# A change to a kernel

A Trainium2 kernel in raw Bass. Each change is traced through the code before it is run; then its result is given, and at the end why.

## The inputs

The reference program's inputs, by name, type and shape:

~~~text
x: float32 [64, 128, 128]
ctx_1024: float32 [64, 120, 128]
L0_xattn_Wq: float32 [128, 128]
L0_xattn_bq: float32 [128]
L0_xattn_Wk: float32 [128, 128]
L0_xattn_bk: float32 [128]
L0_xattn_Wv: float32 [128, 128]
L0_xattn_bv: float32 [128]
L0_ffn_router_w: float32 [8, 128]
L0_ffn_actor_w1: float32 [50, 128]
L0_ffn_actor_b1: float32 [50]
L0_ffn_actor_w2: float32 [6, 50]
L0_ffn_actor_b2: float32 [6]
L0_ffn_gate_w: float32 [8, 336, 128]
L0_ffn_up_w: float32 [8, 336, 128]
L0_ffn_down_w: float32 [8, 128, 336]
~~~

## The kernel

This version passes the check below. Parts that the changes do not touch are left out, as marked.

~~~python
from contextlib import ExitStack
import numpy as np
import concourse.bass as bass
from concourse import mybir
F32 = mybir.dt.float32
F16 = mybir.dt.float16
U32 = mybir.dt.uint32
ALU = mybir.AluOpType
ACT = mybir.ActivationFunctionType
AX = mybir.AxisListType
P = 128
BATCHES, CTX = 64, 120
BB = 4
NT = BB * P
NC = BB * CTX
BLOCKS = BATCHES // BB
EXPERTS, HIDDEN = 8, 336
ROWS = P // EXPERTS
TILES = HIDDEN // ROWS
ACTOR, KMAX = 50, 6
EPS = 1e-5
GELU_C, GELU_A = 0.7978845608028654, 0.044715
SCALE = float(P) ** -0.5
G_BANKS, U_BANKS = 2, 3
RING, HRING = 3, 6
DOWN_LAG = 4
PAIR = 2 * TILES
W_TOP = 256.0
H_SCALE = 2.0 ** -7
S_SCALE = 256.0
ROUTE_STEPS = 16
PART = TILES // 3
WEIGHT_PARTS = ((0, 0), (1, 0), (0, 1), (1, 1), (0, 2), (1, 2), (2, 0), (2, 1), (2, 2))
GATE_UP_PARTS = 6
HI_PARTS_OF_SLOT = {BLOCKS - 2: (0, 1), BLOCKS - 1: (1, 2), BLOCKS: (2, 8), BLOCKS + 2: (8, 9)}
MAGNITUDES_OF_SLOT = {(0, 0): (0, 2), (0, 1): (2, 3), (1, 0): (3, 4), (1, 1): (4, 6), (2, 1): (6, 7),
                      (3, 0): (7, 8), (3, 1): (8, 9)}
LO_PARTS_OF_TILE = {4: 7, 9: 8}
def program(nc, x, ctx_t, consts, consts16, gate_t, up_t, down_t, out):
# ... lines 40 to 42 left out
    with ExitStack() as stack:
        def sb(name, shape, dt=F32):
            return stack.enter_context(nc.sbuf_tensor(name, shape, dt))
        def sem(name):
            return stack.enter_context(nc.semaphore(name))
        bank = [stack.enter_context(nc.psum_tensor(f"bank{k}", [P, 512], F32)) for k in range(8)]
        consts_sb = sb("consts_sb", [P, consts.shape[1]])
        start = 0
        def const(width, rows=P):
            nonlocal start
            start += width
            return consts_sb[0:rows, start - width:start]
# ... lines 55 to 62 left out
        sel_sb = consts16_sb[0:2 * EXPERTS, P:]
        bq_scaled = sb("bq_scaled", [P, 1])
        eps_sb = sb("eps_sb", [P, BB])
        neg_half = sb("neg_half", [P, BB])
        work = sb("work", [P, 2 * TILES * P])
        raw = [work[:, 0:TILES * P], work[:, TILES * P:], sb("raw_down", [P, TILES * P])[:]]
        w_hi = [sb(f"{n}_hi", [P, TILES * P], F16) for n in ("gate", "up", "down")]
        w_lo = [sb(f"{n}_lo", [P, TILES * P], F16) for n in ("gate", "up", "down")]
        w_abs = sb("w_abs", [P, 3, 3])
        w_top = sb("w_top", [P, 3, 3])
        w_max = sb("w_max", [P, 3])
        w_pow = sb("w_pow", [P, 3])
        w_inv = sb("w_inv", [P, 3])
        w_mul = sb("w_mul", [P, 3])
        silu_scale = sb("silu_scale", [P, 1])
        h_scale = sb("h_scale", [P, 1])
        y_scale = sb("y_scale", [P, 2])
        x2_all = sb("x2_all", [P, BLOCKS, BB, P])
        xn_hi = sb("xn_hi", [P, BLOCKS, NT], F16)
        xn_lo = sb("xn_lo", [P, BLOCKS, NT], F16)
        route_exp = sb("route_exp", [P, BLOCKS, BB, EXPERTS])
        actor_log = sb("actor_log", [P, BLOCKS, BB, KMAX])
        x_in = [sb(f"x_in{k}", [P, BB, P]) for k in range(2)]
        ctx_in = [sb(f"ctx_in{k}", [P, NC]) for k in range(2)]
        stats1 = sb("stats1", [P, BB, 6])
        mv1 = [sb(f"mv1_{k}", [P, BB, 2]) for k in range(2)]
        ve1 = sb("ve1", [P, BB])
        rstd1 = sb("rstd1", [P, BB])
        xn_nat = [sb(f"xn_nat{k}", [P, BB, P]) for k in range(2)]
        xn_t = sb("xn_t", [P, NT])
        q_t = sb("q_t", [P, NT])
        k_t = sb("k_t", [P, NC])
        v_sb = [sb(f"v_sb{k}", [CTX, BB * P]) for k in range(2)]
        neg_max = [sb(f"neg_max{k}", [P, BB]) for k in range(2)]
        probs = sb("probs", [P, BB, CTX])
        sums = [sb(f"sums{k}", [P, BB]) for k in range(2)]
        inv_sum = sb("inv_sum", [P, BB])
        probs_t = sb("probs_t", [CTX, BB * P])
        stats2 = sb("stats2", [P, BB, 6])
        mv2 = [sb(f"mv2_{k}", [P, BB, 2]) for k in range(2)]
        ve2 = sb("ve2", [P, BB])
        rstd2 = [sb(f"rstd2_{k}", [P, BB]) for k in range(2)]
        xn2_nat = [sb(f"xn2_nat{k}", [P, BB, P]) for k in range(2)]
        xn2_t = sb("xn2_t", [P, NT])
        route_max = sb("route_max", [P, BB])
        a_sb = [sb(f"a_sb{k}", [ACTOR, NT]) for k in range(2)]
        shared = [sb(f"shared{k}", [P, NT]) for k in range(5)]
        a_sq, a_poly, a_arg, a_tanh, a_gelu2 = (buf[0:ACTOR, :] for buf in shared)
        al_raw = sb("al_raw", [P, BB, KMAX])
        silu, weighted, hid = ([work[:, (r * RING + k) * NT:(r * RING + k + 1) * NT] for k in range(RING)]
                               for r in range(3))
        hid_hi = [sb(f"hid_hi{k}", [P, NT], F16) for k in range(HRING)]
        hid_lo = [sb(f"hid_lo{k}", [P, NT], F16) for k in range(HRING)]
        p_sum = sb("p_sum", [P, BB])
        p_inv = sb("p_inv", [P, BB])
        prob = sb("prob", [P, BB, EXPERTS])
        al_max = sb("al_max", [P, BB])
        al_less = sb("al_less", [P, BB, KMAX])
        al_cand = sb("al_cand", [P, BB, KMAX])
        k_less1 = sb("k_less1", [P, BB])
        beats = sb("beats", [P, BB, EXPERTS, EXPERTS])
        ties = sb("ties", [P, BB, EXPERTS, EXPERTS])
        ties_lo = sb("ties_lo", [P, BB, EXPERTS, EXPERTS])
        ahead = sb("ahead", [P, BB, EXPERTS, EXPERTS])
        rank = sb("rank", [P, BB, EXPERTS])
        chosen = sb("chosen", [P, BB, EXPERTS])
        score = sb("score", [P, BB, EXPERTS])
        score16 = sb("score16", [P, BB, 2 * EXPERTS], F16)
        score_t = sb("score_t", [2 * EXPERTS, NT], F16)
        score_bc = [shared[k][:] for k in range(2)]
        y_sb = shared[2][:]
        out_sb = [shared[3 + k][:].rearrange("p (b d) -> p b d", b=BB) for k in range(2)]
        consts_in = sem("consts_in")
        weights_in = [sem(f"weights_in{n}") for n in range(9)]
        x_loaded = [sem(f"x_loaded{k}") for k in range(2)]
        ctx_loaded = [sem(f"ctx_loaded{k}") for k in range(2)]
        consts16_in = sem("consts16_in")
        setup_act = sem("setup_act")
        setup_pool = sem("setup_pool")
        w_stat = sem("w_stat")
        w_all = sem("w_all")
        w_chain = sem("w_chain")
        w_hi_done = sem("w_hi_done")
        w_lo_done = sem("w_lo_done")
        ln1_stats, ln1_mv, ln1_ve, ln1_rstd, xn_ready, xb_ready = (
            sem(n) for n in ("ln1_stats", "ln1_mv", "ln1_ve", "ln1_rstd", "xn_ready", "xb_ready"))
        t1_done, xnt_ready, kp_done, kt_ready, vp_done, v_ready, qp_done, qt_ready = (
            sem(n) for n in ("t1_done", "xnt_ready", "kp_done", "kt_ready", "vp_done", "v_ready", "qp_done",
                             "qt_ready"))
        e_done, max_ready, exp_done, pt_done, ptt_ready, o_done, inv_ready, x2_ready = (
            sem(n) for n in ("e_done", "max_ready", "exp_done", "pt_done", "ptt_ready", "o_done", "inv_ready",
                             "x2_ready"))
        ln2_stats, ln2_mv, ln2_ve, ln2_rstd, xn2_ready, t2_done, xn2t_ready, hi_ready, lo_ready = (
            sem(n) for n in ("ln2_stats", "ln2_mv", "ln2_ve", "ln2_rstd", "xn2_ready", "t2_done", "xn2t_ready",
                             "hi_ready", "lo_ready"))
        ah_done, a_ready, sq_ready, poly_ready, arg_ready, tanh_ready, gelu_ready, al_done, al_add, al_ready = (
            sem(n) for n in ("ah_done", "a_ready", "sq_ready", "poly_ready", "arg_ready", "tanh_ready",
                             "gelu_ready", "al_done", "al_add", "al_ready"))
        r_done, rmax_ready, rsub_ready, rexp_ready = (
            sem(n) for n in ("r_done", "rmax_ready", "rsub_ready", "rexp_ready"))
        gate_done, up_done, silu_ready, weighted_ready, hid_ready, hid_hi_ready, hid_lo_ready, down_done = (
            sem(n) for n in ("gate_done", "up_done", "silu_ready", "weighted_ready", "hid_ready", "hid_hi_ready",
                             "hid_lo_ready", "down_done"))
        route_step, st_done, st_ready, bc_done, bc_ready, y_ready, yt_done, out_ready = (
            sem(n) for n in ("route_step", "st_done", "st_ready", "bc_done", "bc_ready", "y_ready", "yt_done",
                             "out_ready"))
        stored = [sem(f"stored{k}") for k in range(2)]
        def wait(eng, s, value):
            if not isinstance(value, int) or value > 0:
                eng.wait_ge(s, value)
        def live(slot, lag):
            return not isinstance(slot, int) or 0 <= slot - lag < BLOCKS
        def weight_part(n):
            k, c = WEIGHT_PARTS[n]
            return k, slice(c * PART * P, (c + 1) * PART * P)
        def slots(eng, body):
            for s in range(-1, 4):
                body(s, s % 2)
            with eng.Fori(2, BLOCKS // 2 - 1) as i:
                body(2 * i, 0)
                body(2 * i + 1, 1)
            for s in range(BLOCKS - 2, BLOCKS + 4):
                body(s, s % 2)
        block = stack.enter_context(nc.Block())
        @block.sync
        def _(sp):
            def loads(b, par):
                wait(sp, xb_ready, b - 1)
                wait(sp, xn_ready, b - 1)
                sp.dma_start(x_in[par][:], x_blocks[b]).then_inc(x_loaded[par], 16)
                wait(sp, vp_done, b - 1)
                sp.dma_start(ctx_in[par][:], ctx_blocks[b]).then_inc(ctx_loaded[par], 16)
# ... lines 195 to 212 left out
        def _(pe):
            mm = nc.tensor.matmul
            def upto(s, lag):
                return min(s - lag + 1, BLOCKS) if isinstance(s, int) else s - lag + 1
            def actor_logits(t, to_bank):
                pe.wait_ge(gelu_ready, t + 1)
                for b in range(BB):
                    last = mm(to_bank[:, b * KMAX:(b + 1) * KMAX], a_gelu2[:, b * P:(b + 1) * P], w2_sb,
                              start=True, stop=True)
                last.then_inc(al_done, 1)
            def router(s):
                pe.wait_ge(xn2t_ready, s - 2)
                wait(pe, kt_ready, upto(s, 0))
                if not live(s, 0):
                    pe.wait_ge(rsub_ready, s - 3)
                for b in range(BB):
                    last = mm(bank[1][:, NC + b * EXPERTS:NC + (b + 1) * EXPERTS], xn2_t[:, b * P:(b + 1) * P],
                              router_t, start=True, stop=True)
                last.then_inc(r_done, 1)
            def actor_hidden(s):
                pe.wait_ge(xn2t_ready, s - 2)
                wait(pe, a_ready, s - 3)
                mm(bank[7][0:ACTOR, :], w1_t, xn2_t[:], start=True, stop=True).then_inc(ah_done, 1)
            def slot(s, par):
                if live(s, 1):
                    pe.wait_ge(qt_ready, s)
                    wait(pe, exp_done, BB * (s - 1))
                    for b in range(BB):
                        last = mm(bank[4][:, b * CTX:(b + 1) * CTX], q_t[:, b * P:(b + 1) * P],
                                  k_t[:, b * CTX:(b + 1) * CTX], start=True, stop=True)
                    last.then_inc(e_done, 1)
                if live(s, 2):
                    pe.wait_ge(ptt_ready, s - 1)
                    pe.wait_ge(v_ready, s - 1)
                    wait(pe, x2_ready, s - 2)
                    for b in range(BB):
                        last = mm(bank[6][:, b * P:(b + 1) * P], probs_t[:, b * P:(b + 1) * P],
                                  v_sb[par][:, b * P:(b + 1) * P], start=True, stop=True)
                    last.then_inc(o_done, 1)
                if live(s, 0):
                    pe.wait_ge(xn_ready, s + 1)
                    wait(pe, xn2t_ready, s - 3)
                    for b in range(BB):
                        last = nc.tensor.transpose(bank[0][:, b * P:(b + 1) * P], xn_nat[par][:, b, :], ident_sb)
                    last.then_inc(t1_done, 1)
                    pe.wait_ge(ctx_loaded[par], 8 * (s - par) + 16)
                    wait(pe, kt_ready, s)
                    wait(pe, rsub_ready, s - 3)
                    mm(bank[1][:, 0:NC], wk_t, ctx_in[par][:], start=True, stop=True).then_inc(kp_done, 1)
                    wait(pe, v_ready, s)
                    for b in range(BB):
                        last = mm(bank[2][0:CTX, b * P:(b + 1) * P], ctx_in[par][:, b * CTX:(b + 1) * CTX], wv_t,
                                  start=True, stop=True)
                    last.then_inc(vp_done, 1)
                if live(s, 3):
                    pe.wait_ge(xn2_ready, s - 2)
                    wait(pe, xnt_ready, upto(s, 0))
                    for b in range(BB):
                        last = nc.tensor.transpose(bank[0][:, b * P:(b + 1) * P], xn2_nat[1 - par][:, b, :], ident_sb)
                    last.then_inc(t2_done, 1)
                if live(s, 0):
                    pe.wait_ge(xnt_ready, s + 1)
                    wait(pe, qt_ready, s)
                    wait(pe, al_add, s - 4)
                    mm(bank[3][:], wq_t, xn_t[:], start=True, stop=True).then_inc(qp_done, 1)
                if live(s, 1):
                    pe.wait_ge(exp_done, BB * s)
                    wait(pe, ptt_ready, s - 1)
                    for b in range(BB):
                        last = nc.tensor.transpose(bank[5][0:CTX, b * P:(b + 1) * P], probs[:, b, :], ident_sb)
                    last.then_inc(pt_done, 1)
                if live(s, 3):
                    if live(s, 0):
                        router(s)
                        actor_hidden(s)
                    else:
                        actor_hidden(s)
                        router(s)
                if live(s, 4) and live(s, 2):
                    wait(pe, qt_ready, upto(s, 0))
                    actor_logits(s - 4, bank[3])
            pe.wait_ge(consts_in, 16)
            slots(pe, slot)
            def score_transposes(t):
                pe.wait_ge(route_step, ROUTE_STEPS * (t + 1))
                wait(pe, out_ready, t - 2)
                for b in range(BB):
                    last = nc.tensor.transpose(bank[7][0:2 * EXPERTS, :].bitcast(F16)[:, b * P:(b + 1) * P],
                                               score16[:, b, :], ident16_sb)
                last.then_inc(st_done, 1)
            def score_broadcast(t):
                pe.wait_ge(st_ready, t + 1)
                mm(bank[7][:], sel_sb, score_t[:], start=True, stop=True).then_inc(bc_done, 1)
            def result_transposes(t):
                pe.wait_ge(y_ready, t + 1)
                wait(pe, bc_ready, t + 3 if not isinstance(t, int) else min(t + 3, BLOCKS))
                for b in range(BB):
                    last = nc.tensor.transpose(bank[7][:, b * P:(b + 1) * P], y_sb[:, b * P:(b + 1) * P], ident_sb)
                last.then_inc(yt_done, 1)
            def split_product(dst, w, tile, hi, lo, start, stop):
                cols = slice(tile * P, (tile + 1) * P)
                mm(dst, w_hi[w][:, cols], lo, start=start, stop=False)
                mm(dst, w_lo[w][:, cols], hi, start=False, stop=False)
                return mm(dst, w_hi[w][:, cols], hi, start=False, stop=stop)
            def down(i, p):
                j, par = p % TILES, (p // TILES) % 2
                tile = PAIR * i + p
                pe.wait_ge(hid_lo_ready, tile + 1)
                if j == 0:
                    wait(pe, y_ready, 2 * i + par - 1)
                split_product(bank[5 + par][:], 2, j, hid_hi[p % HRING][:], hid_lo[p % HRING][:],
                              j == 0, j == TILES - 1).then_inc(down_done, 1)
            def pair(i, first):
                for p in range(PAIR):
# ... lines 327 to 357 left out
                    if j == 18 and not (first and par == 0):
                        result_transposes(t - 1)
            pe.wait_ge(lo_ready, BLOCKS)
            pe.wait_ge(hi_ready, BLOCKS)
            pe.wait_ge(al_ready, BLOCKS - 2)
            pe.wait_ge(rsub_ready, BLOCKS)
            pe.wait_ge(x2_ready, BLOCKS)
            pe.wait_ge(a_ready, BLOCKS)
            pe.wait_ge(consts16_in, 16)
            score_transposes(0)
            pair(0, True)
            with pe.Fori(1, BLOCKS // 2 - 1) as i:
                pair(i, False)
            pair(BLOCKS // 2 - 1, False)
            for p in range(PAIR - DOWN_LAG, PAIR):
                down(BLOCKS // 2 - 1, p)
            result_transposes(BLOCKS - 1)
        @block.scalar
        def _(act):
            af = nc.scalar.activation
            def weight_high(n):
                k, cols = weight_part(n)
                act.wait_ge(w_chain, 5)
                af(w_hi[k][:, cols], raw[k][:, cols], ACT.Copy, scale=w_mul[:, k:k + 1]).then_inc(w_hi_done, 1)
            def tanh(t):
                act.wait_ge(arg_ready, t + 1)
                wait(act, gelu_ready, t)
                af(a_tanh, a_arg, ACT.Tanh, scale=GELU_C).then_inc(tanh_ready, 1)
            def slot(s, par):
                if live(s, 0):
                    act.wait_ge(t1_done, s + 1)
                    wait(act, qp_done, s)
                    af(xn_t[:], bank[0][:], ACT.Copy).then_inc(xnt_ready, 1)
                if live(s, 1):
                    pe_prev = 1 - par
                    act.wait_ge(max_ready, s)
                    wait(act, pt_done, s - 1)
                    wait(act, inv_ready, s - 2)
                    for b in range(BB):
                        af(probs[:, b, :], bank[4][:, b * CTX:(b + 1) * CTX], ACT.Exp, bias=neg_max[pe_prev][:, b:b + 1],
                           accum_out=sums[pe_prev][:, b:b + 1]).then_inc(exp_done, 1)
                if live(s, 0):
                    act.wait_ge(kp_done, s + 1)
                    wait(act, e_done, s)
                    af(k_t[:], bank[1][:, 0:NC], ACT.Identity, bias=bk_col).then_inc(kt_ready, 1)
                if live(s, 3):
                    act.wait_ge(t2_done, s - 2)
                    wait(act, ah_done, s - 3)
                    wait(act, hi_ready, s - 3)
                    wait(act, lo_ready, s - 3)
                    af(xn2_t[:], bank[0][:], ACT.Copy).then_inc(xn2t_ready, 1)
                if live(s, 4) and live(s, 3):
                    tanh(s - 4)
                if live(s, 0):
                    act.wait_ge(qp_done, s + 1)
                    af(q_t[:], bank[3][:], ACT.Identity, bias=bq_scaled[:], scale=SCALE).then_inc(qt_ready, 1)
                if live(s, 4):
                    act.wait_ge(rsub_ready, s - 3)
                    af(route_exp[:, s - 4, :, :], route_exp[:, s - 4, :, :], ACT.Exp).then_inc(rexp_ready, 1)
                if live(s, 1):
                    act.wait_ge(pt_done, s)
                    wait(act, o_done, s - 1)
                    af(probs_t[:], bank[5][0:CTX, :], ACT.Copy).then_inc(ptt_ready, 1)
                if live(s, 3):
                    act.wait_ge(ah_done, s - 2)
                    wait(act, gelu_ready, s - 4)
                    af(a_sb[1 - par][:], bank[7][0:ACTOR, :], ACT.Identity, bias=b1_col)\
                        .then_inc(a_ready, 1)
                    act.wait_ge(a_ready, s - 2)
                    wait(act, poly_ready, s - 3)
                    af(a_sq, a_sb[1 - par][:], ACT.Square, scale=GELU_A ** 0.5).then_inc(sq_ready, 1)
                if isinstance(s, int):
                    for n in range(*HI_PARTS_OF_SLOT.get(s, (0, 0))):
                        weight_high(n)
            def score_copy(t):
                act.wait_ge(st_done, t + 1)
                wait(act, bc_done, t)
                af(score_t[:], bank[7][0:2 * EXPERTS, :].bitcast(F16)[:, 0:NT], ACT.Copy).then_inc(st_ready, 1)
            def score_spread(t, par):
                act.wait_ge(bc_done, t + 1)
                wait(act, weighted_ready, TILES * (t - 1))
                af(score_bc[par], bank[7][:], ACT.Copy, scale=1.0 / S_SCALE).then_inc(bc_ready, 1)
            def result_copy(t, par):
                act.wait_ge(down_done, TILES * (t + 1))
                wait(act, yt_done, t)
                af(y_sb, bank[5 + par][:], ACT.Copy, scale=y_scale[:, 1:2]).then_inc(y_ready, 1)
            def high_part(i, p):
                tile = PAIR * i + p
                act.wait_ge(hid_ready, tile + 1)
                wait(act, down_done, tile - HRING + 1)
                af(hid_hi[p % HRING][:], hid[p % RING], ACT.Copy).then_inc(hid_hi_ready, 1)
            def pair(i, first):
                for p in range(PAIR):
# ... lines 451 to 454 left out
                    wait(act, weighted_ready, tile - RING + 1)
                    af(silu[p % RING], bank[p % G_BANKS][:], ACT.Silu, scale=silu_scale[:]).then_inc(silu_ready, 1)
                    if p >= 2 or not first:
                        high_part(i, p - 2)
# ... lines 459 to 466 left out
            act.wait_ge(consts_in, 16)
            af(bq_scaled[:], bq_col, ACT.Copy, scale=SCALE).then_inc(setup_act, 1)
            act.wait_ge(setup_act, 1)
            nc.scalar.preload_act_table(ACT.Exp)
# ... lines 471 to 485 left out
        def _(pool):
            g = nc.gpsimd
            g.memset(eps_sb[:], EPS).then_inc(setup_pool, 1)
            g.memset(neg_half[:], -0.5).then_inc(setup_pool, 1)
            pool.wait_ge(setup_pool, 2)
            pool.wait_ge(consts_in, 16)
            def slot(s, par):
                nxt = 1 - par
                if live(s, 4):
                    pool.wait_ge(sq_ready, s - 3)
                    wait(pool, arg_ready, s - 4)
                    g.tensor_tensor(a_poly, a_sq, a_sb[par][:], ALU.mult).then_inc(poly_ready, 1)
                    pool.wait_ge(poly_ready, s - 3)
                    wait(pool, tanh_ready, s - 4)
                    g.tensor_tensor(a_arg, a_poly, a_sb[par][:], ALU.add).then_inc(arg_ready, 1)
                if live(s, 0):
                    g.tensor_tensor(x2_all[:, s, :, :], x_in[par][:],
                                    bv_sb.unsqueeze(1).broadcast_to([P, BB, P]), ALU.add).then_inc(xb_ready, 1)
                if live(s, -1):
                    pool.wait_ge(ln1_mv, s + 2)
                    wait(pool, ln1_rstd, s + 1)
                    g.tensor_tensor(ve1[:], mv1[nxt][:, :, 1], eps_sb[:], ALU.add).then_inc(ln1_ve, 1)
                    pool.wait_ge(ln1_ve, s + 2)
                    wait(pool, xn_ready, s + 1)
                    g.tensor_tensor(rstd1[:], ve1[:], neg_half[:], ALU.pow).then_inc(ln1_rstd, 1)
                if live(s, 2):
                    pool.wait_ge(ln2_mv, s - 1)
                    wait(pool, ln2_rstd, s - 2)
                    g.tensor_tensor(ve2[:], mv2[par][:, :, 1], eps_sb[:], ALU.add).then_inc(ln2_ve, 1)
                    pool.wait_ge(ln2_ve, s - 1)
                    wait(pool, xn2_ready, s - 3)
                    g.tensor_tensor(rstd2[par][:], ve2[:], neg_half[:], ALU.pow).then_inc(ln2_rstd, 1)
                if live(s, 3):
                    pool.wait_ge(hi_ready, s - 2)
                    g.tensor_tensor(xn_lo[:, s - 3, :], xn2_t[:], xn_hi[:, s - 3, :], ALU.subtract).then_inc(lo_ready, 1)
                if isinstance(s, int) and s == 3:
                    pool.wait_ge(w_stat, 9)
                    g.partition_all_reduce(w_top[:].rearrange("p k c -> p (k c)"), w_abs[:].rearrange("p k c -> p (k c)"), P,
                                            bass.bass_isa.ReduceOp.max).then_inc(w_all, 1)
            slots(pool, slot)
            with pool.Fori(0, BLOCKS // 2) as i:
                for p in range(PAIR):
                    par, j = divmod(p, TILES)
                    tile = PAIR * i + p
                    if j == 0:
                        pool.wait_ge(bc_ready, 2 * i + par + 1)
                    pool.wait_ge(silu_ready, tile + 1)
                    pool.wait_ge(up_done, tile + 1)
                    g.tensor_tensor(weighted[p % RING], silu[p % RING], score_bc[par], ALU.mult)\
                        .then_inc(weighted_ready, 1)
        @block.vector
        def _(dve):
            v = nc.vector
            def weight_magnitude(n):
                k, c = divmod(n, 3)
                dve.wait_ge(weights_in[n], 16)
                v.tensor_reduce(w_abs[:, k, c:c + 1], raw[k][:, c * PART * P:(c + 1) * PART * P], AX.X, ALU.max,
                                apply_absolute_value=True).then_inc(w_stat, 1)
            def weight_magnitudes(s, place):
                if isinstance(s, int):
                    for n in range(*MAGNITUDES_OF_SLOT.get((s, place), (0, 0))):
                        weight_magnitude(n)
            def weight_scales():
# ... lines 549 to 553 left out
                v.tensor_scalar(w_pow[:].bitcast(U32), w_pow[:].bitcast(U32), 0x7F800000, None, ALU.bitwise_and)\
                    .then_inc(w_chain, 1)
                dve.wait_ge(w_chain, 3)
                v.reciprocal(w_inv[:], w_pow[:]).then_inc(w_chain, 1)
                dve.wait_ge(w_chain, 4)
                v.tensor_scalar(w_mul[:], w_inv[:], W_TOP / 2, None, ALU.mult).then_inc(w_chain, 1)
                v.tensor_scalar(silu_scale[:], w_pow[:, 0:1], 2 / W_TOP, None, ALU.mult)
                v.tensor_scalar(h_scale[:], w_inv[:, 0:1], H_SCALE / 2, None, ALU.mult)
                v.tensor_tensor(y_scale[:, 0:1], w_pow[:, 0:1], w_pow[:, 1:2], ALU.mult).then_inc(w_chain, 1)
                dve.wait_ge(w_chain, 6)
                v.tensor_scalar(y_scale[:, 1:2], y_scale[:, 0:1], w_pow[:, 2:3], 8.0 / (W_TOP * W_TOP * H_SCALE),
                                ALU.mult, ALU.mult).then_inc(w_chain, 1)
            def weight_low(n):
                k, cols = weight_part(n)
                dve.wait_ge(w_hi_done, n + 1)
                v.scalar_tensor_tensor(w_lo[k][:, cols], raw[k][:, cols], w_mul[:, k:k + 1], w_hi[k][:, cols],
                                       ALU.mult, ALU.subtract).then_inc(w_lo_done, 1)
            def row_max(t, p):
                dve.wait_ge(e_done, t + 1)
                wait(dve, exp_done, BB * (t - 1))
                v.tensor_reduce(neg_max[p][:], bank[4][:, 0:NC].rearrange("p (b n) -> p b n", b=BB), AX.X,
                                ALU.max, negate=True).then_inc(max_ready, 1)
            def norm2(t, p):
                dve.wait_ge(ln2_rstd, t + 1)
                wait(dve, t2_done, t - 1)
                for b in range(BB):
                    last = v.tensor_scalar(xn2_nat[p][:, b, :], x2_all[:, t, b, :], mv2[p][:, b, 0:1],
                                           rstd2[p][:, b:b + 1], ALU.subtract, ALU.mult)
                last.then_inc(xn2_ready, 1)
            def residual(t, p):
                wait(dve, x2_ready, t)
                v.reciprocal(inv_sum[:], sums[p][:]).then_inc(inv_ready, 1)
                dve.wait_ge(o_done, t + 1)
                dve.wait_ge(xb_ready, t + 1)
                dve.wait_ge(inv_ready, t + 1)
                for b in range(BB):
                    last = v.scalar_tensor_tensor(x2_all[:, t, b, :], bank[6][:, b * P:(b + 1) * P],
                                                  inv_sum[:, b:b + 1], x2_all[:, t, b, :], ALU.mult, ALU.add)
                last.then_inc(x2_ready, 1)
            def stats_1(t, p):
                wait(dve, ln1_mv, t)
                dve.wait_ge(x_loaded[p], 8 * (t - p) + 16)
                for b in range(BB):
                    last = v.bn_stats(stats1[:, b, :], x_in[p][:, b, :])
                last.then_inc(ln1_stats, 1)
                dve.wait_ge(ln1_stats, t + 1)
                wait(dve, xn_ready, t - 1)
            def aggregate_1(t, p):
                for b in range(BB):
                    last = v.bn_aggr(mv1[p][:, b, :], stats1[:, b, :])
                last.then_inc(ln1_mv, 1)
            def norm1(t, p):
                dve.wait_ge(ln1_rstd, t + 1)
                wait(dve, t1_done, t - 1)
                for b in range(BB):
                    last = v.tensor_scalar(xn_nat[p][:, b, :], x_in[p][:, b, :], mv1[p][:, b, 0:1],
                                           rstd1[:, b:b + 1], ALU.subtract, ALU.mult)
                last.then_inc(xn_ready, 1)
            def stats_2_waits(t):
                dve.wait_ge(x2_ready, t + 1)
                wait(dve, ln2_mv, t)
            def stats_2(t):
                for b in range(BB):
                    last = v.bn_stats(stats2[:, b, :], x2_all[:, t, b, :])
                last.then_inc(ln2_stats, 1)
                dve.wait_ge(ln2_stats, t + 1)
                wait(dve, xn2_ready, t - 1)
            def aggregate_2(t, p):
                for b in range(BB):
                    last = v.bn_aggr(mv2[p][:, b, :], stats2[:, b, :])
                last.then_inc(ln2_mv, 1)
            def values(t, p):
                dve.wait_ge(vp_done, t + 1)
                wait(dve, o_done, t - 1)
                v.tensor_copy(v_sb[p][:], bank[2][0:CTX, :]).then_inc(v_ready, 1)
            def gelu(t, p):
                dve.wait_ge(tanh_ready, t + 1)
                wait(dve, al_done, t)
                v.scalar_tensor_tensor(a_gelu2, a_tanh, 1.0, a_sb[p][:], ALU.add, ALU.mult).then_inc(gelu_ready, 1)
            def actor_logits(t, of_bank):
                dve.wait_ge(al_done, t + 1)
                wait(dve, al_ready, t)
                v.scalar_tensor_tensor(al_raw[:], of_bank[:, 0:BB * KMAX].rearrange("p (b k) -> p b k", b=BB), 0.5,
                                       b2_sb.unsqueeze(1).broadcast_to([P, BB, KMAX]), ALU.mult, ALU.add)\
                    .then_inc(al_add, 1)
                dve.wait_ge(al_add, t + 1)
                v.tensor_scalar(actor_log[:, t, :, :], al_raw[:], -30.0, 30.0, ALU.max, ALU.min).then_inc(al_ready, 1)
            router_logits = bank[1][:, NC:NC + BB * EXPERTS].rearrange("p (b e) -> p b e", b=BB)
            def router_max(t):
                dve.wait_ge(r_done, t + 1)
                wait(dve, rsub_ready, t)
                v.tensor_reduce(route_max[:], router_logits, AX.X, ALU.max).then_inc(rmax_ready, 1)
            def router_less_max(t):
                dve.wait_ge(rmax_ready, t + 1)
                v.tensor_tensor(route_exp[:, t, :, :], router_logits,
                                route_max[:].unsqueeze(2).broadcast_to([P, BB, EXPERTS]), ALU.subtract)\
                    .then_inc(rsub_ready, 1)
            def high(t):
                dve.wait_ge(xn2t_ready, t + 1)
                v.tensor_copy(xn_hi[:, t, :], xn2_t[:]).then_inc(hi_ready, 1)
            def slot(s, par):
                nxt = 1 - par
                if isinstance(s, int) and s >= BLOCKS:
                    return
                if live(s, 1):
                    row_max(s - 1, nxt)
                if live(s, 3):
                    norm2(s - 3, nxt)
                if live(s, 2):
                    residual(s - 2, par)
                if live(s, -1):
                    stats_1(s + 1, nxt)
                if live(s, 2):
                    stats_2_waits(s - 2)
                weight_magnitudes(s, 0)
                if live(s, 0):
                    values(s, par)
                if live(s, -1):
                    aggregate_1(s + 1, nxt)
                if live(s, 4):
                    gelu(s - 4, par)
                if live(s, 2):
                    stats_2(s - 2)
                if live(s, 3):
                    router_max(s - 3)
                if live(s, 2):
                    aggregate_2(s - 2, par)
                if live(s, 3):
                    router_less_max(s - 3)
                weight_magnitudes(s, 1)
                if live(s, -1):
                    norm1(s + 1, nxt)
                if live(s, 3):
                    high(s - 3)
                if live(s, 4):
                    actor_logits(s - 4, bank[3])
                if isinstance(s, int) and s == BLOCKS - 2:
                    weight_scales()
            def drain():
                z = BLOCKS - 1
                row_max(z, 1)
                norm2(z - 2, 1)
                residual(z - 1, 0)
                dve.wait_ge(rexp_ready, 1)
                route_probs(0)
                route_count(0)
                gelu(z - 3, 0)
                stats_2_waits(z - 1)
                stats_2(z - 1)
                router_max(z - 2)
                aggregate_2(z - 1, 0)
                router_less_max(z - 2)
                high(z - 2)
                actor_logits(z - 3, bank[3])
                route_rank(0)
                residual(z, 1)
                stats_2_waits(z)
                stats_2(z)
                aggregate_2(z, 1)
                norm2(z - 1, 0)
                gelu(z - 2, 1)
                high(z - 1)
                norm2(z, 1)
                router_max(z - 1)
                router_less_max(z - 1)
                weight_low(0)
                weight_low(1)
                high(z)
                gelu(z - 1, 0)
                route_scores(0)
                actor_logits(z - 2, bank[3])
                router_max(z)
                router_less_max(z)
                weight_low(2)
                weight_low(3)
                weight_low(4)
                weight_low(5)
                actor_logits(z - 1, bank[4])
                gelu(z, 1)
                weight_low(6)
            def step(ins, t, n):
                ins.then_inc(route_step, 1)
                dve.wait_ge(route_step, ROUTE_STEPS * t + n)
            def over(col, n):
                return col.unsqueeze(2).broadcast_to([P, BB, n])
            def route_probs(t):
                step(v.tensor_reduce(p_sum[:], route_exp[:, t, :, :], AX.X, ALU.add), t, 1)
                step(v.reciprocal(p_inv[:], p_sum[:]), t, 2)
                step(v.tensor_tensor(prob[:], route_exp[:, t, :, :], over(p_inv[:], EXPERTS), ALU.mult), t, 3)
            def route_count(t):
                step(v.tensor_reduce(al_max[:], actor_log[:, t, :, :], AX.X, ALU.max), t, 4)
                step(v.tensor_tensor(al_less[:], actor_log[:, t, :, :], over(al_max[:], KMAX), ALU.is_lt), t, 5)
                step(v.scalar_tensor_tensor(al_cand[:], al_less[:], float(EXPERTS),
                                            iota_sb.unsqueeze(1).broadcast_to([P, BB, KMAX]), ALU.mult, ALU.add), t, 6)
                step(v.tensor_reduce(k_less1[:], al_cand[:], AX.X, ALU.min), t, 7)
            def route_rank(t):
                shape = [P, BB, EXPERTS, EXPERTS]
                mine = prob[:].unsqueeze(3).broadcast_to(shape)
                other = prob[:].unsqueeze(2).broadcast_to(shape)
                step(v.tensor_tensor(beats[:], other, mine, ALU.is_gt), t, 8)
                step(v.tensor_tensor(ties[:], other, mine, ALU.is_equal), t, 9)
                step(v.tensor_tensor(ties_lo[:], ties[:], tri_sb.unsqueeze(1).broadcast_to(shape), ALU.mult), t, 10)
                step(v.tensor_tensor(ahead[:], beats[:], ties_lo[:], ALU.add), t, 11)
                step(v.tensor_reduce(rank[:], ahead[:], AX.X, ALU.add), t, 12)
            def route_scores(t):
                step(v.tensor_tensor(chosen[:], rank[:], over(k_less1[:], EXPERTS), ALU.is_le), t, 13)
                step(v.tensor_tensor(score[:], prob[:], chosen[:], ALU.mult), t, 14)
                wait(dve, st_done, t)
                step(v.tensor_scalar(score16[:, :, 0:EXPERTS], score[:], S_SCALE, None, ALU.mult), t, 15)
                step(v.scalar_tensor_tensor(score16[:, :, EXPERTS:], score[:], S_SCALE, score16[:, :, 0:EXPERTS],
                                            ALU.mult, ALU.subtract), t, 16)
            def result(t, par):
                dve.wait_ge(yt_done, t + 1)
                if not isinstance(t, int) or t >= 2:
                    dve.wait_ge(stored[par], 8 * (t - par))
                v.tensor_tensor(out_sb[par], bank[7][:].rearrange("p (b d) -> p b d", b=BB), x2_all[:, t, :, :],
                                ALU.add).then_inc(out_ready, 1)
            def low_part(i, p):
                tile = PAIR * i + p
                dve.wait_ge(hid_hi_ready, tile + 1)
                v.tensor_tensor(hid_lo[p % HRING][:], hid[p % RING], hid_hi[p % HRING][:], ALU.subtract)\
                    .then_inc(hid_lo_ready, 1)
            def pair(i, first):
                last_pair = isinstance(i, int) and i == BLOCKS // 2 - 1
                for p in range(PAIR):
# ... lines 779 to 786 left out
                    v.scalar_tensor_tensor(hid[p % RING], bank[2 + p % U_BANKS][:], h_scale[:], weighted[p % RING],
                                           ALU.mult, ALU.mult).then_inc(hid_ready, 1)
                    if first and p == 4:
                        actor_logits(BLOCKS - 1, bank[7])
# ... lines 791 to 812 left out
def kernel(x, ctx_1024, L0_xattn_Wq, L0_xattn_bq, L0_xattn_Wk, L0_xattn_bk, L0_xattn_Wv, L0_xattn_bv,
# ... lines 814 to 817 left out
    def units(w):
        w = np.asarray(w).reshape(EXPERTS, TILES, ROWS, P)
        return w.transpose(3, 1, 0, 2).reshape(P, TILES * P)
    down = np.asarray(L0_ffn_down_w).reshape(EXPERTS, P, TILES, ROWS).transpose(0, 3, 2, 1).reshape(P, TILES * P)
    col = np.arange(P)
    def rows(a, n=P):
        a = np.asarray(a)
        if a.ndim == 1:
            return np.broadcast_to(a, (n, a.size))
        return np.concatenate([a, np.zeros((n - a.shape[0], a.shape[1]), a.dtype)])
# ... lines 828 to 845 left out
    args = [nc.dram_tensor(f"in_{n}", a.shape, mybir.dt.from_np(a.dtype), kind="ExternalInput").ap()
            for n, a in arrays.items()]
    args.append(nc.dram_tensor("out", (BATCHES * P, P), F32, kind="ExternalOutput").ap())
# ... lines 849 to 852 left out
~~~

## The check

Each version is built for the chip and then run in the instruction-level simulator with its race detector on. The run must end, and the outputs must be finite and agree with the reference within bounds. A version can fail by a data race, a semaphore race, a deadlock, NaN or inf, wrong values, a read of memory that it has not written, or a refusal by the build. The simulator fills memory that was never written with NaN and refuses most reads of bytes that still belong to an earlier tile. The race detector takes semaphore waits and drains, with what follows from them, as order. Queue order serves between TensorE's matmuls and transposes, except in the row-tile case below; on another engine it does not order a compute instruction's write after an earlier compute instruction's read, whatever the distance. It also counts as data races, when nothing orders them, two engines on one PSUM bank and 32-partition quadrant, reads included; two matmuls from different row tiles of one tiling mode into one bank and quadrant; and two Pool instructions in which different Q7 cores both read or both write the same 16 partitions, the cores being counted from each operand's start partition. A wait on an engine's compute instruction covers its earlier compute instructions. Most reads of SBUF or PSUM bytes last written under another tensor's name are refused, padding included.

## Change 1, to the kernel above

~~~diff
--- before.py
+++ after.py
@@ -87,7 +87,8 @@
         stats1 = sb("stats1", [P, BB, 6])
         mv1 = [sb(f"mv1_{k}", [P, BB, 2]) for k in range(2)]
         ve1 = sb("ve1", [P, BB])
-        rstd1 = sb("rstd1", [P, BB])
+        rstd1 = [sb(f"rstd1_{k}", [P, BB]) for k in range(2)]
+        shift1 = [sb(f"shift1_{k}", [P, BB]) for k in range(2)]
         xn_nat = [sb(f"xn_nat{k}", [P, BB, P]) for k in range(2)]
         xn_t = sb("xn_t", [P, NT])
         q_t = sb("q_t", [P, NT])
@@ -102,6 +103,7 @@
         mv2 = [sb(f"mv2_{k}", [P, BB, 2]) for k in range(2)]
         ve2 = sb("ve2", [P, BB])
         rstd2 = [sb(f"rstd2_{k}", [P, BB]) for k in range(2)]
+        shift2 = [sb(f"shift2_{k}", [P, BB]) for k in range(2)]
         xn2_nat = [sb(f"xn2_nat{k}", [P, BB, P]) for k in range(2)]
         xn2_t = sb("xn2_t", [P, NT])
         route_max = sb("route_max", [P, BB])
@@ -144,17 +146,17 @@
         w_chain = sem("w_chain")
         w_hi_done = sem("w_hi_done")
         w_lo_done = sem("w_lo_done")
-        ln1_stats, ln1_mv, ln1_ve, ln1_rstd, xn_ready, xb_ready = (
-            sem(n) for n in ("ln1_stats", "ln1_mv", "ln1_ve", "ln1_rstd", "xn_ready", "xb_ready"))
+        ln1_stats, ln1_mv, ln1_ve, ln1_rstd, ln1_shift, xn_ready, xb_ready = (
+            sem(n) for n in ("ln1_stats", "ln1_mv", "ln1_ve", "ln1_rstd", "ln1_shift", "xn_ready", "xb_ready"))
         t1_done, xnt_ready, kp_done, kt_ready, vp_done, v_ready, qp_done, qt_ready = (
             sem(n) for n in ("t1_done", "xnt_ready", "kp_done", "kt_ready", "vp_done", "v_ready", "qp_done",
                              "qt_ready"))
         e_done, max_ready, exp_done, pt_done, ptt_ready, o_done, inv_ready, x2_ready = (
             sem(n) for n in ("e_done", "max_ready", "exp_done", "pt_done", "ptt_ready", "o_done", "inv_ready",
                              "x2_ready"))
-        ln2_stats, ln2_mv, ln2_ve, ln2_rstd, xn2_ready, t2_done, xn2t_ready, hi_ready, lo_ready = (
-            sem(n) for n in ("ln2_stats", "ln2_mv", "ln2_ve", "ln2_rstd", "xn2_ready", "t2_done", "xn2t_ready",
-                             "hi_ready", "lo_ready"))
+        ln2_stats, ln2_mv, ln2_ve, ln2_rstd, ln2_shift, xn2_ready, t2_done, xn2t_ready, hi_ready, lo_ready = (
+            sem(n) for n in ("ln2_stats", "ln2_mv", "ln2_ve", "ln2_rstd", "ln2_shift", "xn2_ready", "t2_done",
+                             "xn2t_ready", "hi_ready", "lo_ready"))
         ah_done, a_ready, sq_ready, poly_ready, arg_ready, tanh_ready, gelu_ready, al_done, al_add, al_ready = (
             sem(n) for n in ("ah_done", "a_ready", "sq_ready", "poly_ready", "arg_ready", "tanh_ready",
                              "gelu_ready", "al_done", "al_add", "al_ready"))
@@ -383,7 +385,23 @@
                 act.wait_ge(arg_ready, t + 1)
                 wait(act, gelu_ready, t)
                 af(a_tanh, a_arg, ACT.Tanh, scale=GELU_C).then_inc(tanh_ready, 1)
+            def norm1(t, p):
+                act.wait_ge(ln1_shift, t + 1)
+                wait(act, t1_done, t - 1)
+                for b in range(BB):
+                    last = af(xn_nat[p][:, b, :], x_in[p][:, b, :], ACT.Identity, bias=shift1[p][:, b:b + 1],
+                              scale=rstd1[p][:, b:b + 1])
+                last.then_inc(xn_ready, 1)
+            def norm2(t, p):
+                act.wait_ge(ln2_shift, t + 1)
+                wait(act, t2_done, t - 1)
+                for b in range(BB):
+                    last = af(xn2_nat[p][:, b, :], x2_all[:, t, b, :], ACT.Identity, bias=shift2[p][:, b:b + 1],
+                              scale=rstd2[p][:, b:b + 1])
+                last.then_inc(xn2_ready, 1)
             def slot(s, par):
+                if live(s, 3):
+                    norm2(s - 3, 1 - par)
                 if live(s, 0):
                     act.wait_ge(t1_done, s + 1)
                     wait(act, qp_done, s)
@@ -408,9 +426,6 @@
                     af(xn2_t[:], bank[0][:], ACT.Copy).then_inc(xn2t_ready, 1)
                 if live(s, 4) and live(s, 3):
                     tanh(s - 4)
-                if live(s, 0):
-                    act.wait_ge(qp_done, s + 1)
-                    af(q_t[:], bank[3][:], ACT.Identity, bias=bq_scaled[:], scale=SCALE).then_inc(qt_ready, 1)
                 if live(s, 4):
                     act.wait_ge(rsub_ready, s - 3)
                     af(route_exp[:, s - 4, :, :], route_exp[:, s - 4, :, :], ACT.Exp).then_inc(rexp_ready, 1)
@@ -418,6 +433,8 @@
                     act.wait_ge(pt_done, s)
                     wait(act, o_done, s - 1)
                     af(probs_t[:], bank[5][0:CTX, :], ACT.Copy).then_inc(ptt_ready, 1)
+                if live(s, -1):
+                    norm1(s + 1, 1 - par)
                 if live(s, 3):
                     act.wait_ge(ah_done, s - 2)
                     wait(act, gelu_ready, s - 4)
@@ -507,7 +524,7 @@
                     g.tensor_tensor(ve1[:], mv1[nxt][:, :, 1], eps_sb[:], ALU.add).then_inc(ln1_ve, 1)
                     pool.wait_ge(ln1_ve, s + 2)
                     wait(pool, xn_ready, s + 1)
-                    g.tensor_tensor(rstd1[:], ve1[:], neg_half[:], ALU.pow).then_inc(ln1_rstd, 1)
+                    g.tensor_tensor(rstd1[nxt][:], ve1[:], neg_half[:], ALU.pow).then_inc(ln1_rstd, 1)
                 if live(s, 2):
                     pool.wait_ge(ln2_mv, s - 1)
                     wait(pool, ln2_rstd, s - 2)
@@ -573,13 +590,20 @@
                 wait(dve, exp_done, BB * (t - 1))
                 v.tensor_reduce(neg_max[p][:], bank[4][:, 0:NC].rearrange("p (b n) -> p b n", b=BB), AX.X,
                                 ALU.max, negate=True).then_inc(max_ready, 1)
-            def norm2(t, p):
+            def shift_1(t, p):
+                dve.wait_ge(ln1_rstd, t + 1)
+                wait(dve, xn_ready, t - 1)
+                v.scalar_tensor_tensor(shift1[p][:], mv1[p][:, :, 0], -1.0, rstd1[p][:], ALU.mult, ALU.mult)\
+                    .then_inc(ln1_shift, 1)
+            def query(t):
+                dve.wait_ge(qp_done, t + 1)
+                wait(dve, e_done, t)
+                v.tensor_scalar(q_t[:], bank[3][:], SCALE, bq_scaled[:], ALU.mult, ALU.add).then_inc(qt_ready, 1)
+            def shift_2(t, p):
                 dve.wait_ge(ln2_rstd, t + 1)
-                wait(dve, t2_done, t - 1)
-                for b in range(BB):
-                    last = v.tensor_scalar(xn2_nat[p][:, b, :], x2_all[:, t, b, :], mv2[p][:, b, 0:1],
-                                           rstd2[p][:, b:b + 1], ALU.subtract, ALU.mult)
-                last.then_inc(xn2_ready, 1)
+                wait(dve, xn2_ready, t - 1)
+                v.scalar_tensor_tensor(shift2[p][:], mv2[p][:, :, 0], -1.0, rstd2[p][:], ALU.mult, ALU.mult)\
+                    .then_inc(ln2_shift, 1)
             def residual(t, p):
                 wait(dve, x2_ready, t)
                 v.reciprocal(inv_sum[:], sums[p][:]).then_inc(inv_ready, 1)
@@ -602,13 +626,6 @@
                 for b in range(BB):
                     last = v.bn_aggr(mv1[p][:, b, :], stats1[:, b, :])
                 last.then_inc(ln1_mv, 1)
-            def norm1(t, p):
-                dve.wait_ge(ln1_rstd, t + 1)
-                wait(dve, t1_done, t - 1)
-                for b in range(BB):
-                    last = v.tensor_scalar(xn_nat[p][:, b, :], x_in[p][:, b, :], mv1[p][:, b, 0:1],
-                                           rstd1[:, b:b + 1], ALU.subtract, ALU.mult)
-                last.then_inc(xn_ready, 1)
             def stats_2_waits(t):
                 dve.wait_ge(x2_ready, t + 1)
                 wait(dve, ln2_mv, t)
@@ -658,7 +675,7 @@
                 if live(s, 1):
                     row_max(s - 1, nxt)
                 if live(s, 3):
-                    norm2(s - 3, nxt)
+                    shift_2(s - 3, nxt)
                 if live(s, 2):
                     residual(s - 2, par)
                 if live(s, -1):
@@ -682,7 +699,9 @@
                     router_less_max(s - 3)
                 weight_magnitudes(s, 1)
                 if live(s, -1):
-                    norm1(s + 1, nxt)
+                    shift_1(s + 1, nxt)
+                if live(s, 0):
+                    query(s)
                 if live(s, 3):
                     high(s - 3)
                 if live(s, 4):
@@ -692,7 +711,7 @@
             def drain():
                 z = BLOCKS - 1
                 row_max(z, 1)
-                norm2(z - 2, 1)
+                shift_2(z - 2, 1)
                 residual(z - 1, 0)
                 dve.wait_ge(rexp_ready, 1)
                 route_probs(0)
@@ -710,10 +729,10 @@
                 stats_2_waits(z)
                 stats_2(z)
                 aggregate_2(z, 1)
-                norm2(z - 1, 0)
+                shift_2(z - 1, 0)
                 gelu(z - 2, 1)
                 high(z - 1)
-                norm2(z, 1)
+                shift_2(z, 1)
                 router_max(z - 1)
                 router_less_max(z - 1)
                 weight_low(0)
~~~

### Trace

1. Hunks in order.
 - `rstd1` becomes two buffers. `shift1[2]`, `shift2[2]` ([P, BB] F32) are added, 16 bytes each per partition.
 - Semaphores `ln1_shift`, `ln2_shift` are added.
 - ScalarE gains `norm1`, `norm2` (Identity, pointer scale and bias), which now raise `xn_ready`, `xn2_ready`. `norm2(s-3)` opens its slot; `norm1(s+1)` follows `probs_t`.
 - ScalarE loses the `q_t` activation on bank 3.
 - Pool writes `rstd1[nxt]`.
 - VectorE gains `shift_1`, `query`, `shift_2` and loses both norms. `query` reads bank 3, writes `q_t` and raises `qt_ready`. Slot and drain calls follow suit.

2. Operand legality. `v.tensor_scalar(q_t[:], bank[3][:], SCALE, bq_scaled[:], ...)` has one PSUM input, an immediate and a [P,1] scalar: legal. `shift_1` computes (mean * -1) * rstd on [P,4] SBUF operands from partition 0: legal. Identity then gives x*rstd - mean*rstd, the old value up to rounding, and q*SCALE + bq*SCALE matches the old one.

3. Who orders `bq_scaled` for VectorE? ScalarE writes it and waits `setup_act` 1 before its slots. `query(0)` waits `qp_done` 1, and that matmul waited `xnt_ready` 1, a later ScalarE instruction. Closed.

4. Norm 1 buffers. For t=0 (s=-1, nxt=0), Pool writes `rstd1[0]`, VectorE waits `ln1_rstd` 1 and writes `shift1[0]`, ScalarE waits `ln1_shift` 1. `x_in` arrival is covered through VectorE's `x_loaded` wait. For t=2 over t=0, Pool waits `xn_ready` 2, `shift_1` waits `xn_ready` 1, and `stats_1` waits `xn_ready` 1 before `mv1[0]` is rewritten. The norm of t=0 had itself waited for its shift, so VectorE's old read of `mv1` is covered. `xn_nat` is guarded by `wait(act, t1_done, t - 1)`. Closed.

5. Norm 2 buffers. At t=10, `rstd2[0]` is rewritten after `xn2_ready` 9, so norm 8 is done; `shift_2(10)` and `stats_2(10)` wait `xn2_ready` 9 too. `x2_all[:, t]` is complete because VectorE passed `x2_ready` t+1 before its shift. `xn2_nat` is guarded by `t2_done` t-1. Closed.

6. Is there a cycle in a middle slot, s=10? PE's energies need `qt_ready` 10, from VectorE slot 9, and `exp_done` 36, from ScalarE slot 9. `row_max(9)`, then `shift_2(7)`, then ScalarE's `norm2(7)` follow. PE's first transposes need `xn_ready` 11, from ScalarE slot 9. `router_less_max(7)` needs the router, which needs `xn2t_ready` 8, earlier in ScalarE slot 10. `shift_1(11)` needs Pool, which needs `xn_ready` 11. `query(10)` needs `qp_done` 11, whose waits are all met. No cycle.

7. The drain, z=15. `shift_2(13)` lets ScalarE slot 16 start. `residual(15)` needs `o_done` 16, hence `ptt_ready` 16 from ScalarE slot 16. `shift_2(14)` releases slot 17 before `gelu(13)` needs its tanh. `shift_2(15)` waits `xn2_ready` 15, given by slot 17's opening `norm2(14)`, and Pool's `rstd2` write waits `xn2_ready` 14. `high(15)` follows `shift_2(15)`. No cycle.

8. Bank 3 and `q_t`. The qp matmul waits `wait(pe, qt_ready, s)` and `al_add` s-4. `actor_logits` on PE waits `qt_ready` s+1 in a middle slot, so VectorE's read is finished. `q_t` is rewritten after `wait(dve, e_done, t)`, so the previous energies have read it. Closed.

9. What else did the old `qt_ready` carry? The removed ScalarE activation came after `af(k_t[:], bank[1][:, 0:NC], ...).then_inc(kt_ready, 1)` in the same slot. A wait on it therefore also covered the `k_t` write. PE's energies read both:
`pe.wait_ge(qt_ready, s)`, `wait(pe, exp_done, BB * (s - 1))`, then `mm(bank[4]..., q_t[...], k_t[...])`. There is no `kt_ready` wait before them. Does another path supply the order?

10. Take s=1, reading `k_t` of block 0. The needed event is `kt_ready` 1. The `exp_done` wait has value 0 and is dropped. PE slot 0 waits `kt_ready` with value 0, also dropped; `router` is not live. Its `xnt_ready` 1 is from a ScalarE instruction before the `k_t` write. `qt_ready` 1 comes from `query(0)`, which waits `qp_done` 1; that matmul waits only `xnt_ready` 1, `qt_ready` 0 and `al_add` -4.

11. Could VectorE's slot 0 carry it through something earlier? `values(0)` waits `vp_done` 1, a PE event. `shift_1(1)` waits `ln1_rstd` 2; Pool had waited `xn_ready` 1, which is `norm1(0)` from ScalarE slot -1, before `k_t`. `norm1(1)` in slot 0 comes after `k_t`, but nothing in this chain waits on it. PE's `wait(pe, kt_ready, s)` with value 1 in slot 1 stands before the kp matmul, after the energies. So the ScalarE write of `k_t` and the TensorE read have no order.

12. Other trips. At s=2, `exp_done` 4 marks the exponentials of block 0, issued in ScalarE slot 1 before that slot's `k_t` write; the Pool chain gives `xn_ready` 2, `norm1(1)` of slot 0. Again `kt_ready` 2 is missing. The same holds at s=3. From s=4 on, the previous slot's `router` waits `kt_ready` upto(s-1, 0) = s, which closes it. The hole is in the first three energy groups.

13. Would stale data show? At s=1 an unwritten `k_t` would be NaN. The write needs only `kp_done` 1, while `query(0)` waits for the later vp and qp matmuls, so it probably lands first. The detector judges order by waits, and the Trainium skill's overview calls unsynchronised concurrent access by independent engines a real hazard.

14. Weighing. Buffers, bank 3, operands and the drain close; the left-out lines of `pair`, `weight_scales` and `kernel` do not enter into slot 1. The fault met first is the read of `k_t` in block 0's energies, unordered with ScalarE's Identity write since `qt_ready` moved to VectorE. That order is missing on every schedule; NaN is only possible. The forecast is a data race on `k_t`.

Verdict before the run: it fails with a data race (chance of passing: 4 in 100).

### Result

The version failed with a data race.

~~~text
RaceCondition: Single-core race (core 0)
READ(k_t) without proper synchronization with prior op WRITE(k_t) which is Activation instruction #9, but this READ is only synchronized with Activation instructions through #8.
Prior Instruction I-2380 : ACT Activation wait:S[kp_done]>=1 out=[dt.float32@k_t_set:[[480, 128], [1, 480]]] in=[dt.float32@bank1_set:[[512, 128], [1, 480]], dt.float32@consts_sb_set+571:[[783, 128], [1, 1]], 1, 0] func=ActivationFunctionType.Identity  update:S[kt_ready]++1
Current Instruction I-158 :  PE Matmult wait:S[qt_ready]>=1 out=[dt.float32@bank4_set:[[512, 128], [1, 120]]] in=[dt.float32@k_t_set:[[480, 128], [1, 120]], dt.float32@q_t_set:[[512, 128], [1, 128]]] start_tensor_calc=True stop_tensor_calc=True tile_size=(128, 128) tile_position=(0, 0) 
~~~

## Trying a fix

Steps 9 to 11 found it: PE's I-158, woken by `qt_ready` 1, reads `k_t`; ACT's I-2380, Activation #9, wrote it, and PE's waits reach only #8. `query` now raises `qt_ready` from VectorE, so the energies must name `kt_ready` s themselves.

~~~diff
--- before.py
+++ after.py
@@ -239,4 +239,5 @@
                 if live(s, 1):
                     pe.wait_ge(qt_ready, s)
+                    pe.wait_ge(kt_ready, s)
                     wait(pe, exp_done, BB * (s - 1))
                     for b in range(BB):
~~~

Energies of block s-1 now wait for the s-th `kt_ready`, raised in ScalarE slot s-1. That write needs only `kp_done` s and `e_done` s-1, both from PE slot s-1, so no cycle arises, and ScalarE alone raises the semaphore, in order. The write over `k_t` already waits `e_done`. The run stopped at the first energies, so a later race or the new rounding of the norms could still show; the buffers and drain recount as closed. Chance of passing: 88 in 100.

The patched version passed the check.

The pass confirms that the added wait removes the race on `k_t`; the patched version was not run on a chip. It is a cure: from s=4 the order already stood, so only the first three energy groups gain any. The change stays whole; by the printed waits, a `kt_ready` t+1 wait in `query` would also do (not run).

The forecast's "needs only" is false: ScalarE's exponentials come first, behind `max_ready`. No cycle follows.

## Why change 1 failed

The rule that decides is the check's: a wait on an engine's compute instruction covers its earlier compute instructions, with what follows from the waits made before them; it does not cover what another engine did without such a chain. In the passing kernel ScalarE wrote `k_t` and then `q_t` in one slot, so one wait on `qt_ready` covered both.

A chip is exposed too: the overview page says engines run in parallel and synchronise only through semaphores. Nothing in the unpatched version forbids a stale read there (not run).

The trace in hindsight. The forecast before the first run was right, by the right cause. Step 9 decided it, by asking what the old `qt_ready` had carried; steps 10 and 11 closed the other paths, and step 12's count of three open energy groups recounts correctly.

One statement is false, in step 7: "`shift_2(15)` waits `xn2_ready` 15, given by slot 17's opening `norm2(14)`". The line `wait(dve, xn2_ready, t - 1)` gives 14, raised by `norm2(13)` in slot 16. The finding of no cycle stands.

The patched version's pass supports the closed steps on buffers, bank 3 and drain, as far as the check sees. Step 13's NaN was not seen in any run.

To carry over. When an instruction that raises a semaphore moves to another engine, list what its old engine had issued before it, and check that every waiter which reads what those earlier instructions wrote, or writes what they read or wrote, still has an order with them, first trips with dropped zero waits included.
